# A change to a kernel

A Trainium2 kernel in raw Bass. Each change is traced through the code before it is run; then its result is given, and at the end why.

## The inputs

From the reference program:

~~~python
kernel_name = 'mk_metaformer_d4_conv_nhwc128_r4_2532b5'
~~~

The reference program's inputs, by name, type and shape:

~~~text
x: float32 [1, 128, 128, 32]
L0_conv_ln_in_w: float32 [32]
L0_conv_ln_in_b: float32 [32]
L0_conv_Wga: float32 [32, 32]
L0_conv_bga: float32 [32]
L0_conv_Wla: float32 [32, 32]
L0_conv_bla: float32 [32]
L0_conv_Wgb: float32 [32, 32]
L0_conv_bgb: float32 [32]
L0_conv_Wlb: float32 [32, 32]
L0_conv_blb: float32 [32]
L0_conv_ln_o_w: float32 [32]
L0_conv_ln_o_b: float32 [32]
L0_conv_Wgo: float32 [32, 32]
L0_conv_bgo: float32 [32]
L0_conv_Wlo: float32 [32, 32]
L0_conv_blo: float32 [32]
L0_ffn_gate_w: float32 [16, 32]
L0_ffn_gate_b: float32 [16]
L0_ffn_weight1: float32 [16, 33, 128]
L0_ffn_weight2: float32 [16, 129, 32]
L1_conv_mask: float32 [1, 128, 128]
L1_conv_w_ap: float32 [32, 32]
L1_conv_b_ap: float32 [32]
L1_conv_w_ag: float32 [32, 32]
L1_conv_b_ag: float32 [32]
L1_conv_w_bp: float32 [32, 32]
L1_conv_b_bp: float32 [32]
L1_conv_w_bg: float32 [32, 32]
L1_conv_b_bg: float32 [32]
L1_conv_w_g: float32 [32, 32]
L1_conv_b_g: float32 [32]
L1_conv_w_z: float32 [32, 32]
L1_conv_b_z: float32 [32]
L1_conv_ln_in_w: float32 [32]
L1_conv_ln_in_b: float32 [32]
L1_conv_ln_out_w: float32 [32]
L1_conv_ln_out_b: float32 [32]
L1_ffn_W: float32 [32, 32]
L1_ffn_V: float32 [32, 32]
L1_ffn_gamma: float32 [32]
L1_ffn_beta: float32 [32]
L2_conv_W: float32 [9, 32, 32]
L2_ffn_W: float32 [32, 32]
L2_ffn_V: float32 [32, 32]
L2_ffn_gamma: float32 [32]
L2_ffn_beta: float32 [32]
L3_conv_norm_g: float32 [32]
L3_conv_norm_b: float32 [32]
L3_conv_w1: float32 [32, 64]
L3_conv_b1: float32 [64]
L3_conv_w2: float32 [32, 64]
L3_conv_b2: float32 [64]
L3_conv_wg: float32 [32, 32]
L3_conv_bg: float32 [32]
L3_conv_onorm_g: float32 [32]
L3_conv_onorm_b: float32 [32]
L3_conv_wo: float32 [32, 32]
L3_conv_bo: float32 [32]
L3_ffn_router_w: float32 [32, 8]
L3_ffn_router_b: float32 [8]
L3_ffn_expert_w: float32 [8, 32, 32]
L3_ffn_expert_b: float32 [8, 32]
~~~

## The kernel

This version passes the check below. Parts that the changes do not touch are left out, as marked.

~~~python
from contextlib import ExitStack
import concourse.bass as bass
from concourse import mybir
from concourse.alu_op_type import AluOpType as ALU
F32 = mybir.dt.float32
I32 = mybir.dt.int32
BF16 = mybir.dt.bfloat16
ACT = mybir.ActivationFunctionType
AX = mybir.AxisListType
N = 128
C = 32
G, S = 4, 32
NC = N * C
GC = G * C
BANK = 512
# ... lines 16 to 19 left out
E0, K0, H0 = 16, 8, 128
SEG = N // E0
SEGI = N // SEG
SEGT = SEGI * N
E3 = 8
SLOTS = 4
HALF_ROWS = G * C // 2
# ... lines 27 to 34 left out
NCH_N = N // CHUNK
NS_N = NCH_N // STREAMS
STREAM_ORDER = ((0, 1), (1, 0))
ROWCH = N // CHUNK
ROWS_S = ROWCH // STREAMS
GENERAL_ROUNDS = G * NCH - 1
GENERAL_SCANS = ROWCH - 1
EPS, EPS_C = 1e-5, 1e-6
TRIS = ("L0", "L1", "L3")
# ... lines 44 to 50 stand in the diff
SCAN_TOL = 2.0 * FIXED_TOL
PAR = {}
_at = 0
for _name, _count in (
    [(f"{l}_w", 160) for l in ("L0", "L1", "L3")] + [(f"{l}_wo", 32) for l in ("L0", "L1", "L3")]
    + [(f"{l}_{v}", 1) for l in ("L0", "L1", "L3") for v in ("lnw", "lnb", "low", "lob")]
    + [("gate", E0), ("gate_b", 1), ("conv", TAPS * C)]
    + [(f"{l}_{v}", n) for l in ("R1", "R2") for v, n in (("W", C), ("VT", C), ("gamma", 1), ("beta", 1))]
    + [("router", E3), ("expert", E3 * C)]
# ... lines 60 to 65 left out
for _name, _count in ([(f"{l}_b", 160) for l in ("L0", "L1", "L3")] + [(f"{l}_bo", 32) for l in ("L0", "L1", "L3")]
                      + [("router_b", E3), ("expert_b", E3 * C)]):
# ... lines 68 to 70 left out
class Stage:
    def __init__(self, name, src, dst, scratch, eps, e2):
        self.name, self.s, self.at = name, {}, {}
        self.src, self.dst, self.scratch = src, dst, scratch
        self.eps, self.e2 = eps, e2
# ... lines 76 to 80 left out
def build(nc, x_d, par_d, row_d, mask_d, w1_d, w2_d, w2l_d, out_d):
    with ExitStack() as ctx:
        def sb(name, shape, dt=F32):
            return ctx.enter_context(nc.sbuf_tensor(name, shape, dt))
        def sem(name):
            return ctx.enter_context(nc.semaphore(name))
        XR = sb("x_rows", [N, NC])
        XC = sb("x_cols", [N, NC])
        Z = sb("z", [N, NC])
        SQR = sb("squares", [N, NC])
        ZT = sb("z_t", [GC, S, N])
        AB = sb("ab", [N, 2 * NC])
# ... lines 93 to 95 left out
        TMP = sb("tmp", [N, 2, 2 * BANK])
        par = sb("par", [GC, NPAR])
        row = sb("row", [1, NROW])
# ... lines 99 to 101 left out
        ident = sb("ident", [N, N])
        d32 = sb("d32", [N, C])
        d16 = sb("d16", [N, E0])
        e16 = sb("e16", [E0, SEG, E0])
        m4 = sb("m4", [N, G])
        m2 = sb("m2", [N, 2])
# ... lines 108 to 110 left out
        same16 = sb("same16", [N, SEG, E0])
        shift = sb("shift", [N, N])
        eps = sb("eps", [N, 4])
# ... lines 114 to 122 left out
        gate_cent = sb("gate_cent", [GC, E0])
        fold = sb("fold", [GC, GC])
        gw = sb("gw", [GC, 2, N])
        PSUM = ctx.enter_context(nc.psum_tensor("psum", [N, 8 * BANK], F32))
        def bank(b, cols=BANK, n=1):
            return PSUM[:, b * BANK:b * BANK + (n - 1) * BANK + cols]
        def blocks(t):
            return t[:, 0:NC].rearrange("p (g s c) -> p g s c", g=G, s=S)
        def pcol(name, rows=GC):
            a, n = PAR[name]
            return par[0:rows, a:a + n]
# ... lines 134 to 139 left out
        par_in = sem("par_in")
# ... lines 141 to 145 left out
        families = {
            "norm": "moments:8 std:8 rstd:8 centred:8 z:8",
            "scale": "moments:8 std:8 rstd:8 z:8",
            "turn": "zt_ps:8 zt:8",
            "weights": "w_half:4 w_dve:4 w_pe:1",
            "ones": "one:8",
            "tri": "zt_ps:8 zt:8 proj:32 sig:32 gate:32 lin:32 k_ps:8 k_act:4 k_dve:4 kt_ps:8 kt:8"
                   " o_ps:8 o_sq:8 o_sum:8 o_std:8 o_rstd:8 o_rg:8 o_mul:8 xg:8 xb:8 done:8",
            "turn_x": "ps:8 act:4 dve:4",
            "rec": "w_sum:1 w_cent:1 w_half:2 w_dve:1 w_pe:1 wx_ps:8 wx:8 bn:4 bnc:2 bn_ps:3 std1:1 bnw:5 step_ps:56 step_y0:29 step_y1:29 edge_ps:2"
                   " edge:3 chk:4 chk_ps:1 flag:2 y_ps:8 done:8",
        }
        shared = {}
        def stage(name, kinds, own="", src=None, dst=None, scratch=None, eps=0, e2=0.0):
            L = Stage(name, src, dst, scratch, eps, e2)
            for kind in kinds.split():
                if kind not in shared:
                    shared[kind] = [0, {}]
                    for word in families[kind].split():
                        shared[kind][1][word.split(":")[0]] = sem(f"{kind}_{word.split(':')[0]}")
                before, sems = shared[kind]
                shared[kind][0] += 1
                for word in families[kind].split():
                    key, n = word.split(":")
                    L.s[key], L.at[key] = sems[key], before * int(n)
            for key in own.split():
                L.s[key], L.at[key] = sem(f"{name}_{key}"), 0
            return L
# ... lines 174 to 176 left out
        t0 = stage("L0", "norm weights ones tri", "bt_ps bt_act bt_dve", src=XC, scratch=XR, eps=0, e2=EPS)
        f0 = stage("F0", "scale turn", "w_gate w_dve lg_ps lg_act pad best top neg cand_ps cand fin mk_ps mk sel exp esum tot_ps tot w wt_ps"
                   " wt_act wt_dve pool_ps pl plt_ps plt h_ps h o_ps outm_ps outm y_ps done", src=XC, eps=1, e2=0.0)
        t1 = stage("L1", "norm weights ones tri", src=XC, scratch=XR, eps=0, e2=EPS)
        r1 = stage("R1", "scale turn rec", "g_ps g_y0 g_y1 g_edge_ps g_edge g_turned", src=XC, eps=1, e2=0.0)
        v1 = stage("V1", "turn_x", src=XC, dst=XR)
        sc = stage("SC", "norm turn", "pads w_dve w_pool conv row0 row1 kept size chk chk_ps flag g_conv g_row0 g_row1 g_turned"
                   " y_ps done", src=XR, eps=2, e2=0.0)
# ... lines 185 to 191 stand in the diff
        t0.ready = X_LOADED
        f0.ready = x_chunks(t0)
        t1.ready = [[(f0.s["done"], min(2 * (q % 4) + 2 + SEGI * (q // 4), SEGI // 2))] for q in range(Q)]
        r1.ready = x_chunks(t1)
        v1.ready = x_done(r1)
        sc.ready = [turned(v1)] * Q
        v2.ready = x_done(sc)
        r2.ready = [turned(v2)] * Q
        t3.ready = x_chunks(r2)
        f3.ready = x_chunks(t3)
        for L in (t0, t1, t3, f3):
            L.function = ACT.Sigmoid
        f0.function = ACT.Exp
        f0.outputs_of, r1.outputs_of = t0, t1
        t3.banks_free = x_done(r2)
        f3.early_banks_free = [(t3.s["o_mul"], t3.at["o_mul"] + S // 4 - 2)]
        f3.banks_free = [(t3.s["o_mul"], t3.at["o_mul"] + S // 4)]
# ... lines 209 to 212 left out
        def over_c(t):
            return t.unsqueeze(3).to_broadcast([N, SQ, G, C])
# ... lines 215 to 219 left out
        def ln_dve_step(dve, L, u):
            X4 = by_block(L.src) if L is sc else blocks(L.src).rearrange("p g s c -> p s g c")
# ... lines 222 to 232 left out
            if 0 <= before < Q:
                r, c = slice(SQ * before, SQ * u), last_channel(L)
# ... lines 235 to 239 left out
                dve.tensor_tensor(Z4[:, r, :, 0:c], X4[:, r, :, 0:c],
                                  ln_moment(before, 1).unsqueeze(3).to_broadcast([N, SQ, G, c]), ALU.subtract)\
                    .then_inc(L.s["centred"], 1)
        def ln_act_step(act, L, u):
            STD, _ = ln_parts()
            q = u
            if 0 <= q < Q:
                act.wait_ge(L.s["moments"], L.at["moments"] + q + 1)
                act.activation(STD[:, q], ln_moment(q, 2), ACT.Sqrt, bias=eps[:, L.eps:L.eps + 1],
                               scale=(1.0 + L.e2) / C).then_inc(L.s["std"], 1)
                if q == Q - 1 and L.function is not None:
# ... lines 251 to 260 left out
        def ln_pool_step(pool, L, u):
            q = u - 1
            if 0 <= q < Q:
# ... lines 264 to 273 left out
                pool.tensor_tensor(Z4[:, r, :, 0:c], values[:, r, :, 0:c],
                                   RSTD[:, q].unsqueeze(3).to_broadcast([N, SQ, G, c]), ALU.mult).then_inc(L.s["z"], 1)
# ... lines 276 to 293 left out
        def turn_pe(pe, L, b, src, ps="zt_ps", act="zt_act", dve="zt_dve"):
# ... lines 295 to 299 left out
        def turn_copy(eng, L, b, dst, done, ps="zt_ps"):
            eng.wait_ge(L.s[ps], L.at[ps] + b + 1)
            if b % 2:
                eng.tensor_copy(dst, bank(b % 2)).then_inc(L.s[done], 1)
            else:
                eng.activation(dst, bank(b % 2), ACT.Copy).then_inc(L.s[done], 1)
# ... lines 306 to 324 left out
        def consts_pool(pool):
            pool.memset(ident[:, :], 0.0).then_inc(const_pool, 1)
# ... lines 327 to 333 left out
            for k, v in enumerate((EPS_C * EPS, EPS, EPS_C)):
                pool.memset(eps[:, k:k + 1], v).then_inc(const_pool, 1)
# ... lines 336 to 339 left out
        def consts_dve(dve):
            dve.wait_ge(const_pool, POOL_CONSTS)
            i3 = ident[:, :]
            dve.tensor_reduce(d32[:, :], i3.rearrange("p (g c) -> p c g", g=G), AX.X, ALU.add).then_inc(const_dve, 1)
            dve.tensor_reduce(m4[:, :], i3.rearrange("p (g c) -> p g c", g=G), AX.X, ALU.add).then_inc(const_dve, 1)
            dve.tensor_reduce(d16[:, :], i3.rearrange("p (s e) -> p e s", e=E0), AX.X, ALU.add).then_inc(const_dve, 1)
            dve.tensor_reduce(m8[:, :], i3.rearrange("p (s e) -> p s e", e=E0), AX.X, ALU.add).then_inc(const_dve, 1)
# ... lines 347 to 351 left out
            dve.tensor_tensor(cent[:, :], cent[:, :], ident[:, :], ALU.add).then_inc(const_dve, 1)
            dve.tensor_scalar(same32[:, :, :], d32[:, :].unsqueeze(1).to_broadcast(g_c), 1.0 / G, None, ALU.mult)\
                .then_inc(const_dve, 1)
            dve.tensor_copy(same16[:, :, :], d16[:, :].unsqueeze(1).to_broadcast([N, SEG, E0])).then_inc(const_dve, 1)
            dve.tensor_copy(e16[:, :, :], d16[0:E0, :].unsqueeze(1).to_broadcast([E0, SEG, E0])).then_inc(const_dve, 1)
# ... lines 357 to 359 left out
            dve.tensor_tensor(fold[:, :], fold[:, :], ident[:, :], ALU.add).then_inc(const_dve, 1)
            dve.tensor_tensor(m2[:, :], m4[:, 0:2], m4[:, 2:4], ALU.add).then_inc(const_dve, 1)
# ... lines 362 to 371 left out
        def tri_weights1_dve(dve, L):
# ... lines 373 to 378 left out
            dve.tensor_tensor(wotmp[l][:, 0:GC].rearrange("p (g c) -> p g c", g=G),
                              wotmp[l][:, GC:].unsqueeze(1).to_broadcast([GC, G, C]),
                              m4[:, :].unsqueeze(2).to_broadcast([GC, G, C]), ALU.mult).then_inc(sm, 1)
        def tri_weights2_dve(dve, L):
            l, sm = L.name, L.s["w_dve"]
            dve.wait_ge(L.s["w_pe"], L.at["w_pe"] + 1)
            dve.wait_ge(const_dve, DVE_CONSTS)
            dve.tensor_tensor(wp[l][:, :, :], bank(L.wbank)[:, 0:5 * C].unsqueeze(1).to_broadcast([GC, 2, 5 * C]),
                              m2[:, :].unsqueeze(2).to_broadcast([GC, 2, 5 * C]), ALU.mult).then_inc(sm, 1)
# ... lines 388 to 390 left out
            if L is t0:
                dve.tensor_copy(gate_cent[:, :], bank(L.wbank)[:, 320:320 + E0]).then_inc(f0.s["w_gate"], 1)
        def tri_weights_pe(pe, L):
# ... lines 394 to 402 left out
            fold_biases(pe, bank(L.wbank)[:, 0:5 * C], scaled[l][:, :], prow(f"{l}_b"), lnb_at[l][:, :], pcol(f"{l}_w", C))\
                .then_inc(L.s["w_pe"], 1)
        TRI_LN = 5
        KB = [2, 3, 4, 5]
# ... lines 407 to 412 left out
        def tri_pe(pe, L):
            l = L.name
            def project(s):
# ... lines 416 to 418 left out
                for h in range(2):
                    rows = slice(h * HALF_ROWS, (h + 1) * HALF_ROWS)
# ... lines 421 to 424 left out
            for b in range(S // 4):
                turn_z_pe(pe, L, b)
                if b == ahead:
                    pe.wait_ge(L.s["w_dve"], L.at["w_dve"] + TRI_W)
# ... lines 429 to 450 left out
            def out_project(b):
# ... lines 452 to 454 left out
                for k in range(4):
                    for h in range(2):
                        rows = slice(h * HALF_ROWS, (h + 1) * HALF_ROWS)
# ... lines 458 to 474 left out
        def k_copy(eng, L, b):
            eng.wait_ge(L.s["k_ps"], L.at["k_ps"] + b + 1)
            out = Z[:, :].rearrange("p (s g c) -> p c g s", g=G, c=C)[:, 4 * b:4 * b + 4]
            src = bank(KB[b % 4]).rearrange("p (c g s) -> p c g s", c=4, g=G)
            if b % 2:
                eng.tensor_copy(out, src).then_inc(L.s["k_dve"], 1)
            else:
                eng.activation(out, src, ACT.Copy).then_inc(L.s["k_act"], 1)
        def tri_act(act, L, after):
            for s in range(S):
                act.wait_ge(L.s["proj"], L.at["proj"] + s + 1)
                act.activation(GATE[:, s * GC:(s + 1) * GC].rearrange("p (h g c) -> p h g c", h=2, g=2),
                               slot(s)[:, :, :, 4 * C:], ACT.Sigmoid).then_inc(L.s["gate"], 1)
                if s >= SLOTS:
                    act.wait_ge(L.s["lin"], L.at["lin"] + s - SLOTS + 1)
                act.activation(SIG[:, s % SLOTS, :].rearrange("p (h g w) -> p h g w", h=2, g=2),
                               slot(s)[:, :, :, 0:2 * C], ACT.Sigmoid).then_inc(L.s["sig"], 1)
# ... lines 492 to 501 left out
            def out_deviation(b):
                act.wait_ge(L.s["o_sum"], L.at["o_sum"] + b + 1)
                act.activation(stats[:, 0, 16 * b:16 * b + 16], stats[:, 2, 16 * b:16 * b + 16], ACT.Sqrt,
                               bias=eps[:, 1:2], scale=1.0 / C).then_inc(L.s["o_std"], 1)
# ... lines 506 to 536 left out
        def tri_dve(dve, L, after):
# ... lines 538 to 567 left out
            def out_gate(b):
                dve.wait_ge(L.s["o_rg"], L.at["o_rg"] + b + 1)
                if b >= 2:
                    dve.wait_ge(L.s["done"], L.at["done"] + b - 1)
                dve.tensor_tensor(TMP[:, b % 2, 0:BANK].rearrange("p (s h f) -> p h s f", s=4, h=2),
                                  o_bank(b)[:, :, :, 0, :],
                                  GATE[:, b * BANK:(b + 1) * BANK].rearrange("p (s h f) -> p h s f", s=4, h=2), ALU.mult)\
# ... lines 575 to 584 left out
        def tri_pool(pool, L, after):
            X4 = blocks(L.src)
            XB = L.scratch
            pool.wait_ge(L.s["w_dve"], L.at["w_dve"] + TRI_W)
# ... lines 589 to 592 left out
            for t in range(TRI_LN + LN_STEPS if after else S // 4 + 4):
                b = t - 3
                if 0 <= b < S // 4:
                    pool.wait_ge(L.s["o_rstd"], L.at["o_rstd"] + b + 1)
                    g = GATE[:, b * BANK:(b + 1) * BANK].rearrange("p (n c) -> p n c", c=C)
                    pool.tensor_tensor(g, g, stats[:, 3, 16 * b:16 * b + 16].unsqueeze(2).to_broadcast([N, 16, C]),
                                       ALU.mult).then_inc(L.s["o_rg"], 1)
                b = t - 4
                if 0 <= b < S // 4:
                    pool.wait_ge(L.s["o_mul"], L.at["o_mul"] + b + 1)
                    pool.tensor_tensor(X4[:, :, 4 * b:4 * b + 4, :].rearrange("p g s c -> p s g c"),
                                       XB[:, b * BANK:(b + 1) * BANK].rearrange("p (s g c) -> p s g c", s=4, g=G),
                                       TMP[:, b % 2, 0:BANK].rearrange("p (s g c) -> p s g c", s=4, g=G), ALU.add)\
                        .then_inc(L.s["done"], 1)
                if after:
                    ln_pool_step(pool, after, t - TRI_LN)
        def turn_x_pe(pe, V):
            src = V.src[:, :].rearrange("p (n c) -> p c n", c=C)
            wait_all(pe, V.ready)
            for b in range(C // 4):
                if b >= 4:
                    pe.wait_ge(V.s["dve" if b % 2 else "act"], V.at["dve" if b % 2 else "act"] + b // 2 - 1)
                for k in range(4):
                    m = pe.transpose(bank(b % 4)[:, k * N:(k + 1) * N], src[:, 4 * b + k, :], ident[:, :])
                m.then_inc(V.s["ps"], 1)
        def turn_x_copy(eng, V, odd):
            dst = V.dst[:, :].rearrange("p (n c) -> p c n", c=C)
            for b in range(odd, C // 4, 2):
                eng.wait_ge(V.s["ps"], V.at["ps"] + b + 1)
                src = bank(b % 4).rearrange("p (c n) -> p c n", c=4)
                if odd:
                    eng.tensor_copy(dst[:, 4 * b:4 * b + 4, :], src).then_inc(V.s["dve"], 1)
                else:
                    eng.activation(dst[:, 4 * b:4 * b + 4, :], src, ACT.Copy).then_inc(V.s["act"], 1)
        LOG = AB[:, 0:SEGT + K0]
        REPL = AB[:, SEGT + K0:2 * (SEGT + K0)]
        PROB = SQR[:, 0:SEGT]
        WGT = SQR[:, SEGT:2 * SEGT]
        WT = GATE[:, 0:SEGI * N].rearrange("p (i f) -> p i f", i=SEGI)
        PM = TMP[:, 0, 0:SEG * C].rearrange("p (s c) -> p s c", s=SEG)
        best = sb("best", [N, 4 * K0])
        top = sb("top", [N, 6, K0])
# ... lines 635 to 641 stand in the diff
        o2 = sb("o2", [C, SEG, E0])
        outm = sb("outm", [N, SEG, C])
        def f0_weights_dve(dve):
            v = gw[:, :, :].rearrange("p q (b r e) -> p q b r e", b=G, r=2)
            dve.wait_ge(f0.s["w_gate"], f0.at["w_gate"] + 1)
            for q in range(2):
                dve.tensor_tensor(v[:, q, :, q, :], gate_cent[:, :].unsqueeze(1).to_broadcast([GC, G, E0]),
                                  m4[:, :].unsqueeze(2).to_broadcast([GC, G, E0]), ALU.mult).then_inc(f0.s["w_dve"], 1)
        def f0_pe(pe):
            L = f0
            pe.wait_ge(L.s["w_dve"], L.at["w_dve"] + 2)
# ... lines 653 to 663 left out
            pe.wait_ge(L.s["top"], L.at["top"] + 1)
            for s in range(SEG):
                m = pe.matmul(bank(6)[0:E0, s * K0:(s + 1) * K0], ident[:, s * E0:(s + 1) * E0], top[:, 0, :],
# ... lines 667 to 680 left out
            for b in range(SEGI // 4):
# ... lines 682 to 684 left out
                for k in range(4):
                    i = 4 * b + k
                    m = pe.transpose(bank(2 + b % 2)[:, k * N:(k + 1) * N], WGT[:, i * N:(i + 1) * N], ident[:, :])
                m.then_inc(L.s["wt_ps"], 1)
                if b == 1:
                    pe.wait_ge(L.s["esum"], L.at["esum"] + 1)
                    pe.matmul(bank(6)[:, 256:257], same16[:, :, :], small[:, 4:5], start=True, stop=True)\
                        .then_inc(L.s["tot_ps"], 1)
                if b >= 1:
# ... lines 694 to 705 stand in the diff
                m = pe.matmul(bank(6)[0:C, 320 + e:321 + e], w2[:, e, :], hid[:, 1, e:e + 1], start=True, stop=True)
            m.then_inc(L.s["o_ps"], 1)
            pe.wait_ge(L.s["plt"], L.at["plt"] + 2)
            pe.matmul(bank(6)[:, 352:352 + C], o2[:, :, :], ident[0:C, 0:C], start=True, stop=True).then_inc(L.s["outm_ps"], 1)
            pe.wait_ge(L.s["outm"], L.at["outm"] + 1)
            for V, count in ((t1, TRI_W), (t3, TRI_W), (f3, 2), (r1, 1), (r2, 1)):
                pe.wait_ge(V.s["w_dve"], V.at["w_dve"] + count)
            for b in range(SEGI // 2):
                if b >= 4:
                    pe.wait_ge(L.s["done"], L.at["done"] + b - 3)
# ... lines 716 to 720 left out
        def f0_act(act):
            L = f0
            for b in range(4):
                act.wait_ge(L.s["lg_ps"], L.at["lg_ps"] + b + 1)
                act.activation(LOG[:, b * BANK:(b + 1) * BANK], bank(AS_FREED[b]), ACT.Identity, bias=pcol("gate_b"))\
                    .then_inc(L.s["lg_act"], 1)
            act.wait_ge(L.s["neg"], L.at["neg"] + 1)
            act.activation(PROB, LOG[:, 0:SEGT], ACT.Exp, bias=small[:, 0:1], accum_out=small[:, 1:2])\
                .then_inc(L.s["exp"], 1)
            act.wait_ge(L.s["mk"], L.at["mk"] + 2)
            act.activation(small[:, 3:4], small[:, 6:7], ACT.Exp, bias=top[:, 0, 0:1], scale=-1.0)\
                .then_inc(L.s["exp"], 1)
            warm_table(act, ACT.Gelu)
            for b in range(0, SEGI // 4, 2):
# ... lines 735 to 746 stand in the diff
                dve.wait_ge(L.s["lg_act"], L.at["lg_act"] + b + 1)
                dve.max(best[:, b * K0:(b + 1) * K0], LOG[:, b * BANK:(b + 1) * BANK]).then_inc(L.s["best"], 1)
            dve.wait_ge(L.s["best"], L.at["best"] + 4)
# ... lines 750 to 756 stand in the diff
            dve.wait_ge(L.s["cand"], L.at["cand"] + 1)
            dve.max(cand[:, 1, 0:K0], cand[:, 0, 0:nk]).then_inc(L.s["fin"], 1)
            dve.wait_ge(L.s["fin"], L.at["fin"] + 1)
            dve.match_replace(out=cand[:, 2, 0:nk], in_to_replace=cand[:, 1, 0:K0], in_values=cand[:, 0, 0:nk],
                              imm_value=-3.0 * FAR).then_inc(L.s["fin"], 1)
            dve.wait_ge(L.s["fin"], L.at["fin"] + 2)
            dve.tensor_tensor(cand[:, 3, 0:nk], cand[:, 2, 0:nk], cand[:, 0, 0:nk], ALU.not_equal).then_inc(L.s["fin"], 1)
            dve.tensor_copy(cand[:, 3, nk:nk + 1], cand[:, 1, 0:1]).then_inc(L.s["fin"], 1)
            dve.wait_ge(L.s["mk_ps"], L.at["mk_ps"] + 1)
            seg = TMP[:, 1, 0:nk].rearrange("p (s k) -> p s k", s=SEG)
            dve.tensor_tensor(seg, bank(7, nk).rearrange("p (s k) -> p s k", s=SEG),
                              m8[:, :].unsqueeze(2).to_broadcast([N, SEG, K0]), ALU.mult).then_inc(L.s["mk"], 1)
            dve.tensor_copy(small[:, 6:7], bank(7)[:, nk:nk + 1]).then_inc(L.s["mk"], 1)
            dve.wait_ge(L.s["mk"], L.at["mk"] + 1)
            dve.tensor_reduce(top[:, 1, :], seg.rearrange("p s k -> p k s"), AX.X, ALU.add).then_inc(L.s["sel"], 1)
            dve.wait_ge(L.s["sel"], L.at["sel"] + 1)
            dve.tensor_tensor(top[:, 2, :], top[:, 1, :], top[:, 0, :], ALU.mult).then_inc(L.s["sel"], 1)
            dve.tensor_scalar(top[:, 3, :], top[:, 1, :], -1.0, FAR, ALU.add, ALU.mult).then_inc(L.s["sel"], 1)
            dve.wait_ge(L.s["sel"], L.at["sel"] + 3)
            dve.tensor_tensor(top[:, 4, :], top[:, 2, :], top[:, 3, :], ALU.add).then_inc(L.s["sel"], 1)
            dve.wait_ge(L.s["sel"], L.at["sel"] + 4)
            dve.match_replace(out=REPL, in_to_replace=top[:, 4, :], in_values=LOG, imm_value=-3.0 * FAR)\
# ... lines 779 to 781 left out
            for b in range(SEGI // 4):
                cols = slice(b * BANK, (b + 1) * BANK)
                dve.scalar_tensor_tensor(out=WGT[:, cols], in0=REPL[:, cols], scalar=-2.0 * FAR, in1=PROB[:, cols],
                                         op0=ALU.is_lt, op1=ALU.mult).then_inc(L.s["w"], 1)
            dve.wait_ge(L.s["exp"], L.at["exp"] + 2)
            dve.tensor_tensor(small[:, 4:5], small[:, 1:2], small[:, 3:4], ALU.mult).then_inc(L.s["esum"], 1)
            for b in range(1, SEGI // 4, 2):
                dve.wait_ge(L.s["wt_ps"], L.at["wt_ps"] + b + 1)
                dve.tensor_copy(WT[:, 4 * b:4 * b + 4, :], bank(2 + b % 2)).then_inc(L.s["wt_dve"], 1)
                if b == 1:
                    dve.wait_ge(L.s["tot_ps"], L.at["tot_ps"] + 1)
                    dve.reciprocal(small[:, 2:3], bank(6)[:, 256:257]).then_inc(L.s["tot"], 1)
                    dve.wait_ge(L.s["tot"], L.at["tot"] + 1)
                    dve.tensor_tensor(small[:, 5:6], small[:, 2:3], small[:, 3:4], ALU.mult).then_inc(L.s["tot"], 1)
                    later_weights_dve(dve)
            dve.wait_ge(L.s["pool_ps"], L.at["pool_ps"] + 1)
            own = m8[:, :].unsqueeze(2).to_broadcast([N, SEG, C])
            dve.wait_ge(L.s["tot"], L.at["tot"] + 2)
            dve.scalar_tensor_tensor(out=PM, in0=bank(7)[:, 128:128 + SEG * C].rearrange("p (s c) -> p s c", s=SEG),
                                     scalar=small[:, 5:6], in1=own, op0=ALU.mult, op1=ALU.mult)\
                .then_inc(L.s["pl"], 1)
            dve.wait_ge(L.s["pl"], L.at["pl"] + 1)
            dve.tensor_reduce(pool32[:, :], PM.rearrange("p s c -> p c s"), AX.X, ALU.add).then_inc(L.s["pl"], 1)
# ... lines 805 to 814 stand in the diff
            dve.wait_ge(L.s["outm_ps"], L.at["outm_ps"] + 1)
            dve.scalar_tensor_tensor(out=outm[:, :, :], in0=bank(6)[:, 352:352 + C].unsqueeze(1).to_broadcast([N, SEG, C]),
                                     scalar=small[:, 5:6], in1=own, op0=ALU.mult, op1=ALU.mult)\
                .then_inc(L.s["outm"], 1)
            xi = XC[:, :].rearrange("p (s i c) -> p i s c", s=SEG, i=SEGI)
            for b in range(SEGI // 2):
                dve.wait_ge(L.s["y_ps"], L.at["y_ps"] + b + 1)
                for k in range(2):
                    x = xi[:, 2 * b + k]
                    i = dve.tensor_tensor(x, x, bank(2 + b % 4)[:, k * SEG * C:(k + 1) * SEG * C]
                                          .rearrange("p (s c) -> p s c", s=SEG), ALU.add)
                i.then_inc(L.s["done"], 1)
# ... lines 827 to 842 left out
        for L in (r1, r2):
            rec_w[L.name] = {k: sb(f"{L.name}_{k}", [GC, GC]) for k in ("wbd", "wraw", "vt")}
            rec_w[L.name] |= {"wbn": wbn, "wbnt": wbnt}
        def rec_weights1_dve(dve, L):
            W, w = rec_w[L.name], pcol(f"{L.name}_W")
            g_c = [GC, G, C]
            groups = m4[:, :].unsqueeze(2).to_broadcast(g_c)
            dve.tensor_reduce(w_cent[:, 0:1], w, AX.X, ALU.add).then_inc(L.s["w_sum"], 1)
            dve.tensor_tensor(W["vt"][:, :].rearrange("p (g c) -> p g c", g=G),
                              pcol(f"{L.name}_VT").unsqueeze(1).to_broadcast(g_c), groups, ALU.mult).then_inc(L.s["w_half"], 1)
            dve.wait_ge(L.s["w_sum"], L.at["w_sum"] + 1)
            dve.tensor_scalar(w_cent[:, 1:], w, float(C), w_cent[:, 0:1], ALU.mult, ALU.subtract).then_inc(L.s["w_cent"], 1)
            dve.wait_ge(L.s["w_cent"], L.at["w_cent"] + 1)
            dve.scalar_tensor_tensor(out=W["wbd"][:, :].rearrange("p (g c) -> p g c", g=G),
                                     in0=w_cent[:, 1:].unsqueeze(1).to_broadcast(g_c), scalar=1.0 / C, in1=groups,
                                     op0=ALU.mult, op1=ALU.mult).then_inc(L.s["w_half"], 1)
        def rec_weights2_dve(dve, L):
            dve.wait_ge(L.s["w_pe"], L.at["w_pe"] + 1)
            dve.tensor_copy(rec_w[L.name]["wraw"][:, :], bank(L.wbank)[:, L.wcol:L.wcol + GC]).then_inc(L.s["w_dve"], 1)
        def rec_weights_pe(pe, L):
            pe.wait_ge(L.s["w_half"], L.at["w_half"] + 2)
            pe.transpose(bank(L.wbank)[:, L.wcol:L.wcol + GC], rec_w[L.name]["wbd"][:, :], ident[:, :])\
                .then_inc(L.s["w_pe"], 1)
# ... lines 866 to 872 left out
        def rec_pe(pe, L):
            W = rec_w[L.name]
            def turn_y(b):
                for s in range(4 * b, 4 * b + 4):
                    m = pe.transpose(bank(4 + b % 4)[:, s % 4 * N:(s % 4 + 1) * N], Y[:, 1:, s], ident[:, :])
                return m
            pe.wait_ge(L.s["w_dve"], L.at["w_dve"] + 1)
# ... lines 880 to 896 left out
            pe.transpose(bank(6)[:, 0:GC], W["wbn"][:, :], ident[:, :]).then_inc(L.s["bn_ps"], 1)
# ... lines 898 to 917 left out
            pe.transpose(bank(1)[0:1, 0:GC], mv[:, 10:11], ident[:, :]).then_inc(L.s["chk_ps"], 1)
# ... lines 919 to 941 left out
            for b in range(4, S // 4):
                pe.wait_ge(L.s["done"], L.at["done"] + b - 3)
                turn_y(b).then_inc(L.s["y_ps"], 1)
        def rec_act(act, L):
            act.wait_ge(L.s["bnc"], L.at["bnc"] + 1)
            act.activation(mv[:, 6:7], mv[:, 5:6], ACT.Sqrt, bias=eps[:, 1:2]).then_inc(L.s["std1"], 1)
# ... lines 948 to 977 left out
        def rec_dve(dve, L, after):
# ... lines 979 to 986 left out
            dve.tensor_tensor(mv[:, 2:3], mv[:, 0:1], bank(6, 1), ALU.subtract).then_inc(L.s["bn"], 1)
# ... lines 988 to 990 left out
            dve.tensor_tensor(mv[:, 4:5], mv[:, 3:4], mv[:, 1:2], ALU.add).then_inc(L.s["bn"], 1)
# ... lines 992 to 1000 left out
            dve.tensor_tensor(mv[:, 9:10], pcol(f"{L.name}_beta"), mv[:, 11:12], ALU.subtract).then_inc(L.s["bnw"], 1)
# ... lines 1002 to 1011 left out
            dve.tensor_tensor(moved[:, 1:, :], inner, old[:, :, :], ALU.subtract).then_inc(L.s["chk"], 1)
            dve.tensor_tensor(moved[:, 0, 1:], Y[:, N, 0:S - 1], Y[:, 0, 1:], ALU.subtract).then_inc(L.s["chk"], 1)
            dve.wait_ge(L.s["edge_ps"], L.at["edge_ps"] + 2)
            dve.tensor_tensor(moved[:, 0, 0:1], bank(0, 1), Y[:, 0, 0:1], ALU.subtract).then_inc(L.s["chk"], 1)
# ... lines 1016 to 1030 left out
            for b in range(1 + LN_STEPS if after else S // 4):
                if b < S // 4:
                    dve.wait_ge(L.s["y_ps"], L.at["y_ps"] + b + 1)
                    x = X4[:, :, 4 * b:4 * b + 4, :].rearrange("p g s c -> p s g c")
                    dve.tensor_tensor(x, x, bank(4 + b % 4).rearrange("p (s g c) -> p s g c", s=4, g=G), ALU.add)\
                        .then_inc(L.s["done"], 1)
# ... lines 1037 to 1046 left out
        def scan_weights_pool(pool):
            pool.memset(toep[:, :, :, :], 0.0).then_inc(sc.s["w_dve"], 1)
            pool.wait_ge(sc.s["w_dve"], sc.at["w_dve"] + 1)
# ... lines 1050 to 1071 left out
        def scan_pe(pe):
# ... lines 1073 to 1085 left out
            for r, (first, steps, before) in enumerate(ROUNDS):
# ... lines 1087 to 1090 left out
                for k in range(steps):
                    for h in range(STREAMS):
                        pe.wait_ge(L.s[f"row{h}"], L.at[f"row{h}"] + before + k + 1)
                        step(first + k, h).then_inc(L.s["conv"], 1)
# ... lines 1095 to 1101 left out
            pe.matmul(bank(1)[0:1, 0:GC], mv[:, 10:11], ident[:, :], start=False, stop=True).then_inc(L.s["chk_ps"], 1)
# ... lines 1103 to 1120 left out
            for b in range(4, NB // 4):
                pe.wait_ge(L.s["done"], L.at["done"] + b - 3)
                turn_rows(b).then_inc(L.s["y_ps"], 1)
        def scan_dve(dve):
            L = sc
            dve.wait_ge(L.s["zt"], L.at["zt"] + NB // 4)
            def row_step(off, h):
                return dve.scalar_tensor_tensor(
                    out=scan_rows(SCN[:, :, 1:1 + NB], off + 1, h),
                    in0=bank(2 + h, ROWS_S * NB).rearrange("p (k n) -> p k n", n=NB), scalar=0.0,
                    in1=scan_rows(RIN, off, h), op0=ALU.max, op1=ALU.add)
            for h in range(STREAMS):
                dve.wait_ge(L.s[f"row{h}"], L.at[f"row{h}"] + 1)
            for r, (first, steps, before) in enumerate(ROUNDS):
# ... lines 1135 to 1139 left out
                for k in range(steps):
                    for h in range(STREAMS):
                        dve.wait_ge(L.s["conv"], L.at["conv"] + 2 * (before + k) + h + 1)
                        row_step(first + k, h).then_inc(L.s[f"row{h}"], 1)
# ... lines 1144 to 1151 left out
            dve.tensor_tensor(differ.rearrange("p (k n) -> p k n", n=NB), kept, ends, ALU.subtract)\
# ... lines 1153 to 1168 left out
            for b in range(NB // 4):
                dve.wait_ge(L.s["y_ps"], L.at["y_ps"] + b + 1)
                x = XR[:, b * BANK:(b + 1) * BANK]
                dve.tensor_tensor(x, x, bank(4 + b % 4), ALU.add).then_inc(L.s["done"], 1)
        wr = sb("wr", [GC, G, E3])
        we = sb("we", [GC, 2, E3 * C])
        rank = sb("rank", [N, E3], BF16)
        NE = N * E3
        RT = [AB[:, k * NE:(k + 1) * NE].rearrange("p (n e) -> p n e", e=E3) for k in range(8)]
        M1, M2, DIF, W1S, W2S = (SQR[:, k * N:(k + 1) * N] for k in range(5))
        ranks16 = sb("ranks16", [N, 2, N, E3], BF16)
        rmax16 = sb("rmax16", [N, 2, N], BF16)
        RANK1, RANK2, R1M, R2M = ranks16[:, 0], ranks16[:, 1], rmax16[:, 0], rmax16[:, 1]
        EPAIRS = S // 2
# ... lines 1183 to 1189 stand in the diff
                return PSUM[:, 4 * BANK:6 * BANK].rearrange("p (g e c) -> p e g c", g=G, e=E3)
            return PSUM[:, 0:G * BANK].rearrange("p (g f) -> p g f", g=G)[:, :, 0:E3 * C]\
                .rearrange("p g (e c) -> p e g c", e=E3)
        F3_COLS = E3 + E3 * C
        def f3_weights_pool(pool):
            for e in range(E3):
                pool.memset(rank[:, e:e + 1], float(E3 - e)).then_inc(f3.s["rank"], 1)
        def f3_weights_dve(dve):
            L = f3
            dve.wait_ge(L.s["w_pe"], L.at["w_pe"] + 1)
            src = bank(L.wbank)
            dve.tensor_tensor(wr[:, :, :], src[:, 0:E3].unsqueeze(1).to_broadcast([GC, G, E3]),
                              m4[:, :].unsqueeze(2).to_broadcast([GC, G, E3]), ALU.mult).then_inc(L.s["w_dve"], 1)
            dve.tensor_tensor(we[:, :, :], src[:, E3:F3_COLS].unsqueeze(1).to_broadcast([GC, 2, E3 * C]),
                              m2[:, :].unsqueeze(2).to_broadcast([GC, 2, E3 * C]), ALU.mult).then_inc(L.s["w_dve"], 1)
        def f3_weights_pe(pe):
            a, b = PAR["router"][0], ROW["router_b"][0]
            fold_biases(pe, bank(f3.wbank)[:, 0:F3_COLS], par[:, a:a + F3_COLS], row[0:1, b:b + F3_COLS])\
                .then_inc(f3.s["w_pe"], 1)
        def f3_pe(pe):
            L = f3
            pe.wait_ge(L.s["w_dve"], L.at["w_dve"] + 2)
            def route(b):
                pe.wait_ge(L.s["zt"], L.at["zt"] + b + 1)
                for s in range(4 * b, 4 * b + 4):
                    m = pe.matmul(bank(6 + s // 16)[:, s % 16 * G * E3:(s % 16 + 1) * G * E3], ZT[:, s, :], wr[:, :, :],
                                  start=True, stop=True)
                return m
            for b in range(S // 4):
                turn_z_pe(pe, L, b)
                if b == 3:
                    wait_all(pe, L.early_banks_free)
# ... lines 1222 to 1228 stand in the diff
                if s >= 2:
                    pe.wait_ge(L.s["e_mul"], L.at["e_mul"] + s - 1)
                if s % 2:
                    for q in range(2):
                        for h in range(2):
                            rows = slice(h * HALF_ROWS, (h + 1) * HALF_ROWS)
                            m = pe.matmul(bank(4 + h)[:, q * E3 * C:(q + 1) * E3 * C], ZT[rows, s, :], we[rows, q, :],
                                          start=True, stop=True)
                else:
                    for g in range(G):
                        rows = slice(g * C, (g + 1) * C)
                        m = pe.matmul(bank(g, E3 * C), ZT[rows, s, :], we[rows, g % 2, :], start=True, stop=True)
                m.then_inc(L.s["e_ps"], 1)
            def add_up(j):
                pe.wait_ge(L.s["e_half"], L.at["e_half"] + min(2 * j + 2, S - 1))
                if j < EPAIRS - 1:
                    pe.wait_ge(L.s["e_quart"], L.at["e_quart"] + j + 1)
                else:
                    pe.wait_ge(L.s["e_last"], L.at["e_last"] + 2)
                if j == 0:
                    pe.wait_ge(L.s["top"], L.at["top"] + F3_LOGITS_READ)
                if j >= 2:
                    pe.wait_ge(L.s["done"], L.at["done"] + j - 1)
                o = bank(6 + j % 2, 2 * GC)
                pe.matmul(o, ident[:, :], HALVES[:, j % 4, 0, :, :], start=True, stop=False)
                for e in (2, 3):
                    pe.matmul(o[:, 0:GC], ident[:, :], HALVES[:, j % 4, e, 0, :], start=False, stop=False)
                pe.matmul(o, ident[:, :], HALVES[:, j % 4, 1, :, :], start=False, stop=True).then_inc(L.s["e_sum"], 1)
            for j in range(EPAIRS):
                expert(2 * j)
                expert(2 * j + 1)
                if j >= SUM_LAG:
                    add_up(j - SUM_LAG)
            for j in range(EPAIRS - SUM_LAG, EPAIRS):
# ... lines 1263 to 1271 stand in the diff
            sm = L.s["top"]
            def then(ins):
                n[0] += 1
# ... lines 1275 to 1299 stand in the diff
                if s >= 4:
                    dve.wait_ge(L.s["e_half"], L.at["e_half"] + s - 3)
                dve.tensor_tensor(WEIGHED[:, s % 4, :].rearrange("p (e g c) -> p e g c", e=E3, g=G), f3_out(s),
                                  wts[:, s].unsqueeze(3).to_broadcast([N, E3, G, C]), ALU.mult).then_inc(L.s["e_mul"], 1)
            def add_pair(j):
                dve.wait_ge(L.s["e_sum"], L.at["e_sum"] + j + 1)
                dve.tensor_tensor(pair_x(j), pair_x(j), bank(6 + j % 2, 2 * GC).rearrange("p (s g c) -> p s g c", s=2, g=G),
                                  ALU.add).then_inc(L.s["done"], 1)
            for j in range(EPAIRS):
# ... lines 1309 to 1312 left out
            dve.wait_ge(L.s["e_mul"], L.at["e_mul"] + S)
            half_sum(dve, S - 1, "e_last")
            dve.wait_ge(L.s["e_last"], L.at["e_last"] + 1)
            quarter_sum(dve, EPAIRS - 1, "e_last")
            for j in range(EPAIRS - SUM_LAG, EPAIRS):
                add_pair(j)
        def pair_x(j):
            return blocks(XC)[:, :, 2 * j:2 * j + 2, :].rearrange("p g s c -> p s g c")
        def half_sum(eng, s, done="e_half"):
            halves = WEIGHED[:, s % 4, :].rearrange("p (a e f) -> p a e f", a=2, f=GC)
            eng.tensor_tensor(HALVES[:, s // 2 % 4, :, s % 2, :], halves[:, 0], halves[:, 1], ALU.add)\
                .then_inc(f3.s[done], 1)
        def quarter_sum(eng, j, done="e_quart"):
            halves = HALVES[:, j % 4, :, 1, :]
# ... lines 1327 to 1334 stand in the diff
                    pool.wait_ge(L.s["e_sum"], L.at["e_sum"] + s // 2 - 3)
                half_sum(pool, s)
                if s % 2:
                    pool.wait_ge(L.s["e_half"], L.at["e_half"] + s + 1)
                    quarter_sum(pool, s // 2)
        for L, b, col in ((t0, 2, 0), (t1, 0, 0), (t3, 1, 0), (f3, 4, 0), (r1, 5, 0), (r2, 5, GC)):
            L.wbank, L.wcol = b, col
        def later_weights_pe(pe):
# ... lines 1343 to 1353 left out
        @block.sync
        def _(sp):
            XC4, D4 = blocks(XC), x_d.rearrange("(g s) j c -> j g s c", g=G)
            for q in range(LOADS):
                if q == 1:
                    sp.dma_start(par[:, :], par_d).then_inc(par_first, 16)
                    sp.dma_start(row[:, :], row_d).then_inc(par_first, 16)
                r = slice(q * S // LOADS, (q + 1) * S // LOADS)
# ... lines 1362 to 1368 stand in the diff
            for b in range(S // 4):
                sp.wait_ge(f3.s["done"], f3.at["done"] + 2 * b + 2)
                for g in range(G):
                    sp.dma_start(out4[:, g, 4 * b:4 * b + 4, :], XC4[:, g, 4 * b:4 * b + 4, :]).then_inc(out_stored, 16)
            sp.wait_ge(out_stored, 16 * G * (S // 4))
        @block.gpsimd
        def _(pool):
            consts_pool(pool)
# ... lines 1377 to 1379 left out
            tri_pool(pool, t0, f0)
# ... lines 1381 to 1389 left out
            tri_pool(pool, t3, f3)
            f3_pool(pool)
        @block.scalar
        def _(act):
            ln_act(act, t0)
            tri_act(act, t0, f0)
# ... lines 1396 to 1405 left out
            tri_act(act, t3, f3)
            f3_act(act)
        @block.vector
        def _(dve):
# ... lines 1410 to 1417 left out
            tri_dve(dve, t0, f0)
# ... lines 1419 to 1427 left out
            tri_dve(dve, t3, f3)
# ... lines 1429 to 1443 left out
def packed(inputs, np):
    def col(a, rows=N):
# ... lines 1446 to 1449 left out
    L0, L1, L3, F0, F3 = "L0_conv_", "L1_conv_", "L3_conv_", "L0_ffn_", "L3_ffn_"
# ... lines 1451 to 1464 left out
    rows = [i[L0 + n] for n in ("bga", "bgb", "bla", "blb", "bgo")]
# ... lines 1466 to 1468 left out
    row = np.concatenate([np.asarray(r) for r in rows])[None, :]
# ... lines 1470 to 1492 left out
~~~

## The check

Each version is built for the chip and then run in the instruction-level simulator with its race detector on. The run must end, and the outputs must be finite and agree with the reference within bounds. A version can fail by a data race, a semaphore race, a deadlock, NaN or inf, wrong values, a read of memory that it has not written, or a refusal by the build. The simulator fills memory that was never written with NaN and refuses most reads of bytes that still belong to an earlier tile. The race detector takes semaphore waits and drains, with what follows from them, as order. Queue order serves between TensorE's matmuls and transposes, except in the row-tile case below; on another engine it does not order a compute instruction's write after an earlier compute instruction's read, whatever the distance. It also counts as data races, when nothing orders them, two engines on one PSUM bank and 32-partition quadrant, reads included; two matmuls from different row tiles of one tiling mode into one bank and quadrant; and two Pool instructions in which different Q7 cores both read or both write the same 16 partitions, the cores being counted from each operand's start partition. A wait on an engine's compute instruction covers its earlier compute instructions. Most reads of SBUF or PSUM bytes last written under another tensor's name are refused, padding included.

## Change 1, to the kernel above

~~~diff
--- before.py
+++ after.py
@@ -44,7 +44,7 @@
 POOL_CONSTS = 11
 DVE_CONSTS = 12
 PAR_FIRST = 16 * 2
-PAR_LOADS = 16 * 4
+PAR_LOADS = 16 * 11
 SCAN_COPIES = 36
 FAR = 1.0e30
 FIXED_TOL = 2.0 ** -22
@@ -185,7 +185,7 @@
         v2 = stage("V2", "turn_x", src=XR, dst=XC)
         r2 = stage("R2", "scale turn rec", "g_ps g_y0 g_y1 g_edge_ps g_edge g_turned", src=XC, eps=1, e2=0.0)
         t3 = stage("L3", "norm weights ones tri", src=XC, scratch=XR, eps=0, e2=EPS)
-        f3 = stage("F3", "norm ones turn", "w_dve w_pe rank hot rt_ps top diff sg e_ps e_mul e_half e_last e_quart e_sum done", src=XC, eps=1, e2=0.0)
+        f3 = stage("F3", "norm ones turn", "w_dve w_pe rank rt_ps top diff sg e_ps e_mul e_half e_last e_quart e_sum done", src=XC, eps=1, e2=0.0)
         x_done = lambda L: [(L.s["done"], L.at["done"] + S // 4)]
         x_chunks = lambda L: [[(L.s["done"], L.at["done"] + q + 1)] for q in range(Q)]
         turned = lambda L: [(L.s["act"], L.at["act"] + 4), (L.s["dve"], L.at["dve"] + 4)]
@@ -635,7 +635,10 @@
         cand = sb("cand", [E0, 4, SEG * K0 + 1])
         small = sb("small", [N, 16])
         pool32 = sb("pool32", [N, C])
-        w1 = sb("w1", [C + 1, E0, H0])
+        pooled = sb("pooled", [N, G, C])
+        HID = PSUM[:, 0:G * BANK].rearrange("p (g f) -> p g f", g=G)[:, :, 0:E0 // G]
+        w1 = sb("w1", [G * C, E0 // G, H0])
+        b1 = sb("b1", [G * C, H0])
         w2 = sb("w2", [H0, E0, C])
         w2l = sb("w2l", [C, E0])
         hid = sb("hid", [N, 2, E0])
@@ -694,12 +697,17 @@
                     pool_rows(b - 1)
             pool_rows(SEGI // 4 - 1).then_inc(L.s["pool_ps"], 1)
             pe.wait_ge(L.s["pl"], L.at["pl"] + 4)
-            pe.matmul(bank(6)[0:C, 264:264 + E0], pool32[:, :], d16[:, :], start=True, stop=True).then_inc(L.s["plt_ps"], 1)
+            pe.matmul(bank(6)[:, 264:264 + E0], pooled[:, :, :], d16[:, :], start=True, stop=True).then_inc(L.s["plt_ps"], 1)
+            pe.wait_ge(par_in, PAR_LOADS)
+            for g in range(G):
+                own = slice(g * C, g * C + E0 // G)
+                pe.matmul(HID[:, g, :], b1[own, :], ident[own, own], start=True, stop=False)
             pe.wait_ge(L.s["plt"], L.at["plt"] + 1)
-            pe.wait_ge(L.s["pad"], L.at["pad"] + 2)
-            pe.wait_ge(par_in, PAR_LOADS)
-            for e in range(E0):
-                m = pe.matmul(bank(6)[:, 288 + e:289 + e], w1[:, e, :], hid[0:C + 1, 0, e:e + 1], start=True, stop=True)
+            for k in range(E0 // G):
+                for g in range(G):
+                    rows, e = slice(g * C, (g + 1) * C), g * E0 // G + k
+                    m = pe.matmul(HID[:, g, k:k + 1], w1[rows, k, :], hid[rows, 0, e:e + 1], start=False,
+                                  stop=k == E0 // G - 1)
             m.then_inc(L.s["h_ps"], 1)
             pe.wait_ge(L.s["h"], L.at["h"] + 1)
             for e in range(E0):
@@ -735,12 +743,10 @@
                 act.wait_ge(L.s["wt_ps"], L.at["wt_ps"] + b + 1)
                 act.activation(WT[:, 4 * b:4 * b + 4, :], bank(2 + b % 2), ACT.Copy).then_inc(L.s["wt_act"], 1)
             act.wait_ge(L.s["h_ps"], L.at["h_ps"] + 1)
-            act.activation(hid[:, 1, :], bank(6)[:, 288:288 + E0], ACT.Gelu).then_inc(L.s["h"], 1)
+            act.activation(hid[:, 1, :].rearrange("p (g k) -> p g k", g=G), HID, ACT.Gelu).then_inc(L.s["h"], 1)
         def f0_pool(pool):
             pool.memset(LOG[:, SEGT:], -FAR).then_inc(f0.s["pad"], 1)
             pool.wait_ge(f0.s["pad"], 1)
-            pool.memset(hid[C:C + 1, 0, :], 1.0).then_inc(f0.s["pad"], 1)
-            pool.wait_ge(f0.s["pad"], 2)
         def f0_dve(dve):
             L = f0
             for b in range(4):
@@ -750,7 +756,7 @@
             dve.max(top[:, 0, :], best[:, :]).then_inc(L.s["top"], 1)
             dve.wait_ge(L.s["top"], L.at["top"] + 1)
             dve.tensor_scalar(small[:, 0:1], top[:, 0, 0:1], -1.0, None, ALU.mult).then_inc(L.s["neg"], 1)
-            dve.wait_ge(L.s["pad"], L.at["pad"] + 2)
+            dve.wait_ge(L.s["pad"], L.at["pad"] + 1)
             dve.wait_ge(L.s["cand_ps"], L.at["cand_ps"] + 1)
             nk = SEG * K0
             dve.tensor_copy(cand[:, 0, 0:nk], bank(6)[0:E0, 0:nk]).then_inc(L.s["cand"], 1)
@@ -805,10 +811,10 @@
             dve.wait_ge(L.s["pl"], L.at["pl"] + 2)
             dve.tensor_reduce(small[:, 7:8], pool32[:, :], AX.X, ALU.add).then_inc(L.s["pl"], 1)
             dve.wait_ge(L.s["pl"], L.at["pl"] + 3)
-            dve.tensor_scalar(pool32[:, :], pool32[:, :], float(C), small[:, 7:8], ALU.mult, ALU.subtract)\
-                .then_inc(L.s["pl"], 1)
+            dve.tensor_scalar(pooled[:, :, :], pool32[:, :].unsqueeze(1).to_broadcast([N, G, C]), float(C), small[:, 7:8],
+                              ALU.mult, ALU.subtract).then_inc(L.s["pl"], 1)
             dve.wait_ge(L.s["plt_ps"], L.at["plt_ps"] + 1)
-            dve.tensor_scalar(hid[0:C, 0, :], bank(6)[0:C, 264:264 + E0], 1.0 / C, None, ALU.mult).then_inc(L.s["plt"], 1)
+            dve.tensor_scalar(hid[:, 0, :], bank(6)[:, 264:264 + E0], 1.0 / C, None, ALU.mult).then_inc(L.s["plt"], 1)
             dve.wait_ge(L.s["o_ps"], L.at["o_ps"] + 1)
             dve.tensor_tensor(o2[:, :, :], bank(6)[0:C, 320:320 + E0].unsqueeze(1).to_broadcast([C, SEG, E0]),
                               w2l[:, :].unsqueeze(1).to_broadcast([C, SEG, E0]), ALU.add).then_inc(L.s["plt"], 1)
@@ -1183,7 +1189,7 @@
         SUM_LAG = 2
         WEIGHED = GATE[:, :].rearrange("p (k f) -> p k f", k=4)
         HALVES = Z[:, :].rearrange("p (j e k f) -> p j e k f", j=4, e=E3 // 2, k=2)
-        F3_LOGITS_READ = 6
+        F3_LOGITS_READ = 20
         LOGITS = bank(6, n=2).rearrange("p (n e) -> p n e", e=E3)
         def f3_out(s):
             if s % 2:
@@ -1222,7 +1228,9 @@
                     for a in range(b - 1):
                         route(a)
                 if b >= 3:
-                    route(b - 1)
+                    m = route(b - 1)
+                    if b == S // 8:
+                        m.then_inc(L.s["rt_ps"], 1)
             wait_all(pe, L.banks_free)
             route(7).then_inc(L.s["rt_ps"], 1)
             def expert(s):
@@ -1263,9 +1271,11 @@
                 add_up(j)
         def f3_act(act):
             L = f3
-            act.wait_ge(L.s["diff"], L.at["diff"] + 1)
-            act.activation(W1S, DIF, ACT.Sigmoid).then_inc(L.s["sg"], 1)
-            act.activation(W2S, DIF, ACT.Sigmoid, scale=-1.0).then_inc(L.s["sg"], 1)
+            for h in range(2):
+                n = slice(h * N // 2, (h + 1) * N // 2)
+                act.wait_ge(L.s["diff"], L.at["diff"] + h + 1)
+                act.activation(W1S[:, n], DIF[:, n], ACT.Sigmoid).then_inc(L.s["sg"], 1)
+                act.activation(W2S[:, n], DIF[:, n], ACT.Sigmoid, scale=-1.0).then_inc(L.s["sg"], 1)
         def f3_dve(dve):
             L = f3
             n = [0]
@@ -1275,25 +1285,30 @@
                 ins.then_inc(sm, 1)
                 dve.wait_ge(sm, n[0])
             def per_e(t):
-                return t.unsqueeze(2).to_broadcast([N, N, E3])
-            ranks = rank[:, :].unsqueeze(1).to_broadcast([N, N, E3])
+                return t.unsqueeze(2).to_broadcast([N, N // 2, E3])
+            ranks = rank[:, :].unsqueeze(1).to_broadcast([N, N // 2, E3])
             dve.wait_ge(L.s["rank"], L.at["rank"] + E3)
-            dve.wait_ge(L.s["rt_ps"], L.at["rt_ps"] + 1)
-            def choose(logits, m, rm, hot, r, second=False):
+            def choose(logits, m, rm, hot, r, dif=None):
                 then(dve.tensor_reduce(m, logits, AX.X, ALU.max))
-                if second:
-                    dve.tensor_tensor(DIF, M1, M2, ALU.subtract).then_inc(L.s["diff"], 1)
+                if dif is not None:
+                    dve.tensor_tensor(dif[0], dif[1], m, ALU.subtract).then_inc(L.s["diff"], 1)
                 then(dve.tensor_tensor(r, logits, per_e(m), ALU.is_equal))
                 then(dve.tensor_tensor(r, r, ranks, ALU.mult))
                 then(dve.tensor_reduce(rm, r, AX.X, ALU.max))
                 then(dve.tensor_tensor(hot, r, per_e(rm), ALU.is_equal))
-            choose(LOGITS, M1, R1M, RT[1], RANK1)
-            then(dve.scalar_tensor_tensor(out=RT[2], in0=RT[1], scalar=-FAR, in1=LOGITS, op0=ALU.mult, op1=ALU.add))
-            choose(RT[2], M2, R2M, RT[3], RANK2, second=True)
-            dve.wait_ge(L.s["sg"], L.at["sg"] + 2)
-            then(dve.tensor_tensor(RT[3], RT[3], per_e(W2S), ALU.mult))
-            dve.wait_ge(L.s["hot"], L.at["hot"] + 1)
-            then(dve.tensor_tensor(RT[4], RT[5], RT[3], ALU.add))
+            for h in range(2):
+                tokens = slice(h * N // 2, (h + 1) * N // 2)
+                m1, m2, dif, w1s, w2s = (t[:, tokens] for t in (M1, M2, DIF, W1S, W2S))
+                first, rest, second, both = (RT[k][:, tokens, :] for k in (1, 2, 3, 4))
+                dve.wait_ge(L.s["rt_ps"], L.at["rt_ps"] + h + 1)
+                choose(LOGITS[:, tokens, :], m1, R1M[:, tokens], first, RANK1[:, tokens, :])
+                then(dve.scalar_tensor_tensor(out=rest, in0=first, scalar=-FAR, in1=LOGITS[:, tokens, :], op0=ALU.mult,
+                                              op1=ALU.add))
+                choose(rest, m2, R2M[:, tokens], second, RANK2[:, tokens, :], (dif, m1))
+                dve.wait_ge(L.s["sg"], L.at["sg"] + 2 * h + 2)
+                then(dve.tensor_tensor(first, first, per_e(w1s), ALU.mult))
+                then(dve.tensor_tensor(second, second, per_e(w2s), ALU.mult))
+                then(dve.tensor_tensor(both, first, second, ALU.add))
             wts = RT[4].rearrange("p (s g) e -> p s e g", g=G)
             def weigh(s):
                 dve.wait_ge(L.s["e_ps"], L.at["e_ps"] + s + 1)
@@ -1327,8 +1342,6 @@
             eng.tensor_tensor(halves[:, 0:2], halves[:, 0:2], halves[:, 2:4], ALU.add).then_inc(f3.s[done], 1)
         def f3_pool(pool):
             L = f3
-            pool.wait_ge(L.s["sg"], L.at["sg"] + 1)
-            pool.tensor_tensor(RT[5], RT[1], W1S.unsqueeze(2).to_broadcast([N, N, E3]), ALU.mult).then_inc(L.s["hot"], 1)
             for s in range(S - 1):
                 pool.wait_ge(L.s["e_mul"], L.at["e_mul"] + s + 1)
                 if s >= 8:
@@ -1362,7 +1375,10 @@
                 for g in range(G):
                     sp.dma_start(XC4[:, g, r, :], D4[:, g, r, :]).then_inc(x_in[q], 16)
             sp.dma_start(mask[:, :], mask_d).then_inc(par_in, 16)
-            sp.dma_start(w1[:, :, :], w1_d).then_inc(par_in, 16)
+            for g in range(G):
+                own = slice(g * E0 // G, (g + 1) * E0 // G)
+                sp.dma_start(w1[g * C:(g + 1) * C, :, :], w1_d[0:C, own, :]).then_inc(par_in, 16)
+                sp.dma_start(b1[g * C:g * C + E0 // G, :], w1_d[C, own, :]).then_inc(par_in, 16)
             sp.dma_start(w2[:, :, :], w2_d).then_inc(par_in, 16)
             sp.dma_start(w2l[:, :], w2l_d).then_inc(par_in, 16)
             out4 = out_d.rearrange("(g s) j c -> j g s c", g=G)
~~~

### Trace

1. Hunks, in order.
 - `PAR_LOADS` goes from 16*4 to 16*11.
 - F3's semaphore list loses `hot`.
 - `pooled` [128,4,32], `HID` (four columns in each of banks 0-3), `w1` [128,4,128] and `b1` [128,128] appear.
 - In `f0_pe`, plt becomes 128 rows wide, bias matmuls open four groups, and 16 row-tiled matmuls accumulate.
 - The Gelu reads `HID`; the ones memset and its `pad` increment go; the DVE wait on `pad` becomes 1.
 - DVE writes `pooled`, then all partitions of `hid[:, 0, :]`.
 - `F3_LOGITS_READ` goes from 6 to 20; `rt_ps` gains an increment at b == 4; `f3_act` and `f3_dve` run in two token halves; Pool loses its `RT[5]` product.
 - The sync queue splits the w1 load into eight DMAs.

2. Loads. The `par_in` DMAs are mask 1, w1 and b1 4*2 = 8, w2 1, w2l 1, total 11, so 176 is the full count. For g=3, `own` is 12..16: `w1[96:128]` takes `w1_d[0:32, 12:16, :]`, shape [32,4,128] on both sides; `b1[96:100]` takes `w1_d[32, 12:16, :]`, shape [4,128] on both. The old load of the whole `w1_d` into [C+1, E0, H0] fixes the source shape. Destinations are disjoint. PE waits `par_in` at `PAR_LOADS` before reading b1 or w1, and only the full count is relied on there. Per partition, w1 falls from 8192 to 2048 bytes while b1 and pooled add 512 each, so space shrinks.

3. pooled and plt. `pooled` = 32*pool32 - sum, broadcast over g, written after pl reaches 3, giving pl 4. PE waits `pl` + 4, then multiplies `pooled` [128 by 128] with `d16`: 128 output partitions, row 32g+c holding channel c. Its start clears bank 6's bits; are open sums there? The printed tot, o_ps and outm matmuls in bank 6 are each start and stop, and the tot column was read by the DVE reciprocal, earlier on DVE than pl. DVE then fills `hid[:, 0, :]` on all 128 rows, so rows 32g..32g+31 exist before `plt` 1.

4. Are banks 0-3 free when the bias matmuls write them? t1's folded weights use bank 0 and t3's bank 1. PE's later wait on `w_dve` of t1, t3, f3, r1, r2 comes only after this write, which looks suspicious. The DVE lines from `later_weights_dve(dve)` to the y loop are all printed and contain no other weight read; that y loop needs `y_ps`, which needs those `w_dve` counts, so the reads sit in or before that call. The call precedes pl 1, so `pl` + 4 covers the reads. Banks 2 and 3 held the WGT transposes: their ACT and DVE copies fill WT, which `pool_rows` consumes. Its waits are left out, but DVE's b = 1 and 3 copies precede pl on DVE, and ACT's b = 2 copy feeds the pooled sum. Logit copies by ACT precede `best`, which DVE waited for.

5. Values in HID. For g=1, `b1[32:36]` against `ident[32:36, 32:36]` gives column k = bias of expert 4+k, start set. By the Trainium skill's PSUM page, that start clears the whole bank over the written quadrants and sets the bits of its four columns. Then k=0..3 each add `w1[32:64, k]` times `hid[32:64, 0, 4+k]` without start, so they accumulate. No later start touches banks 0-3 before the Gelu. The stop flag is set only on the k=3 matmul, which writes column 3; the same page says that flag has no observable effect on hardware.

6. Row tiles. Row tile g writes bank g only: g=0 to bank 0, g=3 to bank 3; bias (4 rows from 32g) and weights (32 rows from 32g) share that tile. Earlier small-K bias folds into banks 0 and 1 are separated by the DVE read and the `pl` wait. Starts are 0/32/64/96 on both operands. No conflicting pair arises.

7. The Gelu reads [128,4,4] over four banks and writes `hid[:, 1, :]` with index 4g+k, matching `w2[:, e]`. PE waits `h` 1 before o_ps and the y matmuls in banks 2-5; DVE sits at `o_ps`. Nothing else touches banks 0-3 meanwhile.

8. Removed `pad` 2: its only job was the ones row, now b1. The remaining pad writer is the LOG tail, count 1, which DVE awaits at `pad` + 1. PE read no padding.

9. F3 routing. With S=32, b=3 runs route 0, 1, 2; b=4 runs route(3) and increments. Routes 0..3 cover s=0..15, all in bank 6, tokens 0..63. Half 0 reads `LOGITS[:, 0:64, :]`, columns 0..511, bank 6 only, while PE goes on in bank 7 and the turning banks. Route(7) gives count 2 for bank 7. No collision.

10. The `top` count. Per half: 5 for the first choose, 1 for the masked logits, 5 for the second, 3 products and sum, total 14. The last logits read is 14+6 = 20, equal to `F3_LOGITS_READ`. `add_up(0)` overwrites bank 6 only then.

11. DVE now starts earlier: can M1 at SQR columns 0..63 overwrite squares still being read? Queue order would not serve. The reads of the squares are left out, but they are DVE's in `tri_dve`, issued ahead of its rstd for chunk 3, and `rt_ps` 1 follows zt 4, hence z and rstd of chunks 0-3. Every later DVE write follows a self-wait on `top`, which covers all DVE work ahead of `f3_dve`. ACT's W1S and W2S writes follow `diff`, likewise. AB's triangle-stage PE reads precede route(3).

12. Handshake. diff 1 → sg 2 → diff 2 → sg 4; ACT's halves match DVE's waits `2 * h + 2`. ACT's turning copies come before `f3_act`, and PE's routing needs nothing from `f3_dve`, so no cycle. `first` is scaled in place after `rest` has read it and been awaited. `both` fills all of RT[4] by halves before `weigh`.

13. Pool loses its wait on `sg` together with its sole use; `half_sum` waits `e_mul`, which follows DVE's `sg` 4 and PE's `e_ps`. No printed line still names `hot`.

14. No fault stands. The riskiest new access is the bias start into banks 0 and 1 over t1's and t3's weights, closed by `pe.wait_ge(L.s["pl"], L.at["pl"] + 4)` after `later_weights_dve(dve)` on DVE. Some doubt stays with the hidden code around SQR. The forecast is a pass.

Verdict before the run: it passes the check (chance of passing: 83 in 100).

### Result

The version passed the check.

## Why change 1 passed

A near version failed with a data race:

~~~text
PsumBankConflict: PSUM bank conflict (core 0): PE WRITE(psum) and the earlier PE WRITE(psum) both use PSUM bank 1, partitions 0-31, and nothing orders them: the earlier instruction is PE instruction #364 and engine PE is only synchronized with PE instructions through #362. PSUM collision: two Tensor Engine matmuls from different row tiles (stationary operands at SBUF partitions 0 and 32, tiling mode 32x128) write the same PSUM bank quadrant (partitions 0-127 and 0-127) without ordering. The PE array runs different row tiles of one tiling mode concurrently; on trn2 this is NRT error 1004 (PSUM_COLLISION) at 4 or more fp32 columns per matmul and silently wrong sums at 1-2 columns.
[cut]
~~~

From that version to this one:

~~~diff
--- before.py
+++ after.py
@@ -45,5 +45,5 @@
 DVE_CONSTS = 12
 PAR_FIRST = 16 * 2
-PAR_LOADS = 16 * 8
+PAR_LOADS = 16 * 11
 SCAN_COPIES = 36
 FAR = 1.0e30
@@ -639,5 +639,5 @@
         HID = PSUM[:, 0:G * BANK].rearrange("p (g f) -> p g f", g=G)[:, :, 0:E0 // G]
         w1 = sb("w1", [G * C, E0 // G, H0])
-        b1 = sb("b1", [E0, H0])
+        b1 = sb("b1", [G * C, H0])
         w2 = sb("w2", [H0, E0, C])
         w2l = sb("w2l", [C, E0])
@@ -701,10 +701,12 @@
             pe.wait_ge(par_in, PAR_LOADS)
             for g in range(G):
-                pe.matmul(HID[:, g, :], b1[:, :], ident[0:E0, g * E0 // G:(g + 1) * E0 // G], start=True, stop=False)
+                own = slice(g * C, g * C + E0 // G)
+                pe.matmul(HID[:, g, :], b1[own, :], ident[own, own], start=True, stop=False)
             pe.wait_ge(L.s["plt"], L.at["plt"] + 1)
             for k in range(E0 // G):
                 for g in range(G):
                     rows, e = slice(g * C, (g + 1) * C), g * E0 // G + k
-                    m = pe.matmul(HID[:, g, k:k + 1], w1[rows, k, :], hid[rows, 0, e:e + 1], start=False, stop=True)
+                    m = pe.matmul(HID[:, g, k:k + 1], w1[rows, k, :], hid[rows, 0, e:e + 1], start=False,
+                                  stop=k == E0 // G - 1)
             m.then_inc(L.s["h_ps"], 1)
             pe.wait_ge(L.s["h"], L.at["h"] + 1)
@@ -1375,6 +1377,7 @@
             sp.dma_start(mask[:, :], mask_d).then_inc(par_in, 16)
             for g in range(G):
-                sp.dma_start(w1[g * C:(g + 1) * C, :, :], w1_d[0:C, g * E0 // G:(g + 1) * E0 // G, :]).then_inc(par_in, 16)
-            sp.dma_start(b1[:, :], w1_d[C, :, :]).then_inc(par_in, 16)
+                own = slice(g * E0 // G, (g + 1) * E0 // G)
+                sp.dma_start(w1[g * C:(g + 1) * C, :, :], w1_d[0:C, own, :]).then_inc(par_in, 16)
+                sp.dma_start(b1[g * C:g * C + E0 // G, :], w1_d[C, own, :]).then_inc(par_in, 16)
             sp.dma_start(w2[:, :, :], w2_d).then_inc(par_in, 16)
             sp.dma_start(w2l[:, :], w2l_d).then_inc(par_in, 16)
~~~

The place most exposed is the set of four `HID` accumulation groups, where K-small matmuls from four row tiles run side by side. The TensorE tiling rule, stated in the message and on the PSUM skill page, is that different row tiles of one tiling mode must not write one bank and quadrant unordered.

Here `own = slice(g * C, g * C + E0 // G)` puts group g's bias rows at partitions 32g to 32g+3, and its weights use `rows` 32g to 32g+31. Both operands of bank g therefore sit in row tile g, so within these groups bank 1 is written only from the row tile at partition 32.

In the near version the bias came from `b1[:, :]` with `ident[0:E0, ...]`, both starting at partition 0, for every g. Bank 1 then received a bias matmul from row tile 0 and `w1[rows, k, :]` products from row tile 32. The message reports exactly that: bank 1, stationary operands at SBUF partitions 0 and 32, tiling mode 32x128. The pair is likely the g = 1 bias and its first weight matmul. The wait on `plt` between them orders PE after DVE's `hid` write, which follows the `plt_ps` matmul; that matmul was issued before the biases, so the wait does not cover them.

The trace in hindsight. The forecast was right. Step 6 decided it: row tile g writes bank g only, with bias and weights in the same tile, which is what the near version broke. Steps 2 and 5 recount correctly: 11 loads give 176, and `b1[32:36]` meets `ident[32:36, 32:36]`.

One sentence is too wide: step 13's "No printed line still names `hot`" holds for the semaphore only, since `def choose(logits, m, rm, hot, r, dif=None):` keeps a parameter of that name. Step 4 rests partly on left-out lines, the body of `later_weights_dve` and the waits of `pool_rows`; step 11 rests on unprinted code for SQR. The pass settles these doubts for the simulator only; no chip run is shown.

To carry over. When small-K matmuls of one tiling mode with operands at different start partitions accumulate into PSUM, check that every such matmul into a given bank and quadrant, bias included, has its operands in the same row tile, or that a wait covering the earlier one or an explicit drain stands between.
